# A change to a kernel

A Trainium2 kernel in raw Bass. Each change is traced through the code before it is run; then its result is given, and at the end why.

## The inputs

The reference program's inputs, by name, type and shape:

~~~text
x: float32 [16, 128, 512]
ctx_1024: float32 [16, 128, 256]
fside_BxSx2_0: float32 [16, 128, 2]
L0_attn_W_Q: float32 [16, 512, 128]
L0_attn_b_Q: float32 [16, 128]
L0_attn_W_K: float32 [16, 512, 128]
L0_attn_b_K: float32 [16, 128]
L0_attn_W_V: float32 [16, 512, 128]
L0_attn_b_V: float32 [16, 128]
L0_attn_W_O: float32 [16, 128, 512]
L0_attn_b_O: float32 [512]
L0_xattn_Wq: float32 [512, 512]
L0_xattn_Wkv: float32 [256, 1024]
L0_xattn_Wout: float32 [512, 512]
L0_xattn_bout: float32 [512]
L0_ffn_router_w: float32 [32, 512]
L0_ffn_e_bias: float32 [32]
L0_ffn_W_gate: float32 [32, 512, 256]
L0_ffn_W_up: float32 [32, 512, 256]
L0_ffn_W_down: float32 [32, 256, 512]
L0_ffn_shared_gate: float32 [512, 512]
L0_ffn_shared_up: float32 [512, 512]
L0_ffn_shared_down: float32 [512, 512]
L1_attn_weight_qkv: float32 [1536, 512]
L1_attn_weight_out: float32 [512, 512]
L1_xattn_Wq: float32 [512, 2048]
L1_xattn_Wk: float32 [256, 2048]
L1_xattn_Wv: float32 [256, 2048]
L1_xattn_Wo: float32 [2048, 512]
L1_xattn_gq: float32 [128]
L1_xattn_gk: float32 [128]
L1_ffn_gate_w: float32 [8, 512]
L1_ffn_gate_proj: float32 [8, 352, 512]
L1_ffn_up_proj: float32 [8, 352, 512]
L1_ffn_down_proj: float32 [8, 512, 352]
~~~

## The kernel

This version passes the check below. Parts that the changes do not touch are left out, as marked.

~~~python
from contextlib import ExitStack
import numpy as np
import concourse.bass as bass
from concourse import mybir
from concourse.alu_op_type import AluOpType
F32 = mybir.dt.float32
F32R = mybir.dt.float32r
I32 = mybir.dt.int32
U32 = mybir.dt.uint32
ALU = mybir.AluOpType
ACT = mybir.ActivationFunctionType
AX = mybir.AxisListType
P = 128
D = 512
C = D // P
B = 16
# ... lines 17 to 19 left out
def done(n):
    return n + 1 + LEAD
def landed(n):
    return 16 * (n + 1)
# ... lines 24 to 31 left out
    def sbuf(self, name, shape, dt=F32):
        return self.ctx.enter_context(self.nc.sbuf_tensor(f"{self.name}_{name}", shape, dt))
# ... lines 34 to 36 left out
    def sems(self, *names):
        return [self.sem(n) for n in names]
def head_start(engine, *sems):
    for s in sems:
        engine.sem_inc(s, LEAD)
# ... lines 42 to 49 left out
def wide_attention(nc, name, psum, ident, x_src, x_dst, w_dram, staged, head, rope=None, rms=None, background=None, keep=None, ahead=None, head_ready=False, router=None):
    G, H = 4, 4
    KC = C if rope else w_dram["ctxT"].shape[2]
    KINDS = "qkvo"
    QK = "qk" if rope else "kq"
    with ExitStack() as ctx:
        st = Stage(nc, ctx, name)
        pQ, pK, pV, pA, pB, pS, pP, pO = psum
        rows_of = {"q": C, "k": KC, "v": KC, "o": H}
        raw, raw_in = staged.tile, staged.parts
        RAW = {"q": 0, "k": 1, "v": 2, "o": 0}
        hi = {n: st.sbuf(f"w{n}_hi", [P, rows_of[n], D], F32R) for n in KINDS}
        lo = {n: st.sbuf(f"w{n}_lo", [P, rows_of[n], D], F32R) for n in KINDS}
# ... lines 63 to 108 left out
        c_in, x_in, y_in, ctx_in, b_in, out_st = st.sems("c_in", "x_in", "y_in", "ctx_in", "b_in", "out_st")
        w_hi = {n: st.sem(f"hi_{n}") for n in KINDS}
        w_lo = {n: st.sem(f"lo_{n}") for n in KINDS}
        pe_x, pe_q, pe_k, pe_v = st.sems("pe_x", "pe_q", "pe_k", "pe_v")
        pe_qt, pe_kt, pe_s, pe_pt, pe_z, pe_o = st.sems("pe_qt", "pe_kt", "pe_s", "pe_pt", "pe_z", "pe_o")
# ... lines 114 to 118 left out
        v_y, v_st, v_mv, v_yn = st.sems("v_y", "v_st", "v_mv", "v_yn")
# ... lines 120 to 156 left out
        def _(sp):
            def weights(n, g):
                if g or n == "o":
                    before = {"q": "o", "o": "q"}.get(n, n)
# ... lines 161 to 202 left out
            def store(b):
                if keep is None:
                    sp.wait_ge(v_yn, done(b))
                    sp.dma_start(x_dst[b], yall[:, b, :]).then_inc(out_st, 16)
# ... lines 207 to 220 left out
        def _(act):
# ... lines 222 to 234 left out
            def source(g, b, par):
# ... lines 236 to 239 left out
                copy = nc.scalar.copy(x_hi[:, par], xall[:, b, :])
                if rms:
                    act.wait_ge(ctx_in, landed(u))
                    copy = nc.scalar.copy(s_hi[:, par], src[:])
# ... lines 244 to 292 left out
        def _(pool):
# ... lines 294 to 297 left out
            def source(g, b, par):
                pool.wait_ge(act_hi, done(B * g + b))
                sub = nc.gpsimd.tensor_tensor(x_lo[:, par].rearrange("p c t -> p (c t)"), xall[:, b, :],
                                              x_hi[:, par].rearrange("p c t -> p (c t)").bitcast(F32), ALU.subtract)
                if rms:
                    sub = nc.gpsimd.tensor_tensor(s_lo[:, par], src[:], s_hi[:, par].bitcast(F32), ALU.subtract)
# ... lines 304 to 615 left out
def narrow_attention(nc, name, banks, ident, x_src, x_dst, w_dram, NH, plan, staged, head, rope=False, causal=False, keep=None, router=None, ahead=None, head_ready=False):
    DH = D // NH
    H = 4
    UN = NH // H
    W = 32
    NBLK = NH * W // P
    ROUNDS = NBLK // 4
# ... lines 623 to 626 left out
    SUBS = W // DH
    with ExitStack() as ctx:
        st = Stage(nc, ctx, name)
# ... lines 630 to 632 left out
        KINDS = "qkvo"
        rows_of = {"q": C, "k": KC, "v": KC, "o": C}
        raw = staged.raw if "o" in staged.raw else {**staged.raw, "o": st.sbuf("wo", [P, C, D])[:]}
        hi = {n: st.sbuf(f"w{n}_hi", [P, rows_of[n], D], F32R) for n in KINDS}
        lo = {n: st.sbuf(f"w{n}_lo", [P, rows_of[n], D], F32R) for n in KINDS}
# ... lines 638 to 679 left out
        c_in, x_in, r_in, ctx_in, out_st = st.sems("c_in", "x_in", "r_in", "ctx_in", "out_st")
        w_hi, w_lo = ({n: st.sem(f"{s}_{n}") for n in KINDS} for s in ("hi", "lo"))
        w_in = staged.w_in
        act_sh, g_sl, v_xl, zl = st.sems("act_sh", "g_sl", "v_xl", "zl")
        pe_x, pe_q, pe_k, pe_v, pe_t, pe_s, pe_pt, pe_z0, pe_z1, pe_o = st.sems(
            "pe_x", "pe_q", "pe_k", "pe_v", "pe_t", "pe_s", "pe_pt", "pe_z0", "pe_z1", "pe_o")
        act_x, act_v, act_t, act_e, act_pt, act_zt, act_tab = st.sems("act_x", "act_v", "act_t", "act_e", "act_pt", "act_zt", "act_tab")
        v_q, v_k, v_sm, v_nm, v_low, v_r0, v_r1, v_z0, v_z1, v_y, v_st, v_mv, v_yn, v_tab = st.sems(
# ... lines 688 to 712 left out
        def _(sp):
# ... lines 714 to 730 left out
            def store(b):
                if keep is None:
                    sp.wait_ge(v_yn, done(b))
                    sp.dma_start(x_dst(b), yn[:]).then_inc(out_st, 16)
# ... lines 735 to 1048 left out
        def _(pe):
# ... lines 1050 to 1052 left out
            def turn_x(b):
                first = isinstance(b, int) and b == 0
# ... lines 1055 to 1063 left out
            def project(n, ps, a_hi, a_lo, sem, parts):
                first, behind = parts
# ... lines 1066 to 1096 left out
            def place(s, j):
                r, block_ = s % 4, 4 * (s // 4) + j
                return 4 * block_ + r, slice(W * r, W * r + W), block_
            def scores(w, s, par):
                pe.wait_ge(v_sm if causal else act_e, done(w - 1))
                for j in range(H):
                    for n in range(2):
                        _, rows, blk = place(s + n, j)
# ... lines 1105 to 1114 left out
            def probs_v(u, b, s, par):
# ... lines 1116 to 1121 left out
                for sums in (False, True):
                    for i in range(2):
                        blk, sub = (s + i) % (UN // 2) // SUBS, (s + i) % SUBS
# ... lines 1125 to 1240 left out
        slot(rounds, n, ahead=n < rest - 1)
def following(i, n, ring):
    return (i, n + 1) if n < ring - 1 else (i + 1, 0)
# ... lines 1244 to 1248 left out
        self.x_in = st.sem(f"{name}_first_in")
    def fetch(self, engine):
        engine.dma_start(self.tile[:], self.source).then_inc(self.x_in, 16)
class Staged:
# ... lines 1253 to 1255 left out
    def fetch(self, engine, n, source):
        rows = source.shape[1]
# ... lines 1258 to 1263 left out
        self.raw = places if short else {n: tile[:, i] for i, n in enumerate("qkv")}
# ... lines 1265 to 1269 left out
        self.nc, self.ident, self.xall, self.base, self.first = nc, ident, xall, base, first
# ... lines 1271 to 1277 left out
        self.pe_x, self.pe_g, self.pe_u, self.pe_o = st.sems("pe_x", "pe_g", "pe_u", "pe_o")
        self.act_x, self.act_g, self.v_h, self.v_b = st.sems("act_x", "act_g", "v_h", "v_b")
# ... lines 1280 to 1340 left out
class CappedRouter:
    NE, K, NG, CAP, DROPPED = 32, 4, 8, 80, 80 * 32
    PAIRS = B // 2
    CHOSEN, PLACED = 23, 7
    def __init__(self, nc, st, tri, ones, ident, xall, w_dram, packed, ready):
        self.nc, self.tri, self.ones, self.ident, self.xall, self.w_dram = nc, tri, ones, ident, xall, w_dram
        self.packed, self.ready = packed, ready
        NE, K, NG = self.NE, self.K, self.NG
        self.rw = st.sbuf("rw", [P, C, NE])
        self.iota = st.sbuf("iota", [P, P])
        self.bias = st.sbuf("bias", [P, NE])
        self.limit = st.sbuf("limit", [P, NE])
# ... lines 1353 to 1362 left out
        self.hot, self.sel = st.sbuf("hot", [P, 2, K, NE]), st.sbuf("sel", [P, 2, NE])
        self.carry, self.pos, self.over = st.sbuf("carry", [P, NE]), st.sbuf("pos", [P, 2, NE]), st.sbuf("over", [P, 2, NE])
        self.prod, self.rowf = st.sbuf("prod", [P, 2, K, NE]), st.sbuf("rowf", [P, 2, K])
        self.rows = st.sbuf("rows", [P, B, K], U32)
        self.c_in, self.pe_x, self.pe_l, self.pe_c, self.act_x, self.act_s, self.v_c, self.v_r, self.v_p, self.sent = st.sems(
            "c_in", "pe_x", "pe_l", "pe_c", "act_x", "act_s", "v_c", "v_r", "v_p", "sent")
    def load(self, sp):
        sp.dma_start(self.rw[:], self.w_dram["rw"]).then_inc(self.c_in, 16)
        sp.dma_start(self.iota[:], self.w_dram["iota"]).then_inc(self.c_in, 16)
        sp.dma_start(self.bias[:], self.w_dram["bias"].partition_broadcast(P)).then_inc(self.c_in, 16)
# ... lines 1373 to 1387 left out
    def count(self, pe, p, bank):
        NE = self.NE
        pe.wait_ge(self.v_r, self.chosen(p, 23))
        first, second = self.sel[:, 0], self.sel[:, 1]
# ... lines 1392 to 1406 left out
        vec = self.nc.vector
# ... lines 1408 to 1413 left out
        vec, v_r, NE = self.nc.vector, self.v_r, self.NE
# ... lines 1415 to 1431 left out
        vec, v_r, NE, NG = self.nc.vector, self.v_r, self.NE, self.NG
# ... lines 1433 to 1449 left out
        vec, v_r, NE, K = self.nc.vector, self.v_r, self.NE, self.K
# ... lines 1451 to 1464 left out
    def place(self, dve, p, bank):
        vec, v_p, NE, K = self.nc.vector, self.v_p, self.NE, self.K
        each = [P, 2, NE]
        dve.wait_ge(self.pe_c, done(p))
        vec.tensor_tensor(self.pos[:], bank[:, 2 * NE:4 * NE].rearrange("p (b e) -> p b e", b=2),
                          self.carry[:].unsqueeze(1).to_broadcast(each), ALU.add).then_inc(v_p, 1)
        dve.wait_ge(v_p, self.placed(p, 1))
        vec.tensor_tensor(self.carry[:], bank[:, 4 * NE:5 * NE], self.carry[:], ALU.add).then_inc(v_p, 1)
        vec.tensor_tensor(self.over[:], self.pos[:], self.limit[:].unsqueeze(1).to_broadcast(each), ALU.is_ge).then_inc(v_p, 1)
        dve.wait_ge(v_p, self.placed(p, 3))
        vec.scalar_tensor_tensor(out=self.pos[:], in0=self.over[:], scalar=2.0 * self.DROPPED, in1=self.pos[:],
                                 op0=ALU.mult, op1=ALU.add).then_inc(v_p, 1)
        dve.wait_ge(v_p, self.placed(p, 4))
        vec.tensor_tensor(self.prod[:], self.hot[:], self.pos[:].unsqueeze(2).to_broadcast([P, 2, K, NE]), ALU.mult).then_inc(v_p, 1)
        dve.wait_ge(v_p, self.placed(p, 5))
        vec.tensor_reduce(self.rowf[:], self.prod[:], AX.X, ALU.add).then_inc(v_p, 1)
        dve.wait_ge(v_p, self.placed(p, 6))
        vec.tensor_scalar(self.rows[:, 2 * p:2 * p + 2], self.rowf[:], float(self.DROPPED), None, ALU.min).then_inc(v_p, 1)
# ... lines 1483 to 1489 left out
        self.nc.gpsimd.indirect_dma_start(self.packed, bass.IndirectOffsetOnAxis(ap=self.rows[:, b, k:k + 1], axis=0),
                                          self.xall[:, b, :], None, bounds_check=self.NE * self.CAP - 1,
                                          oob_is_err=False).then_inc(self.sent, 16)
    def weigh(self, dve, v, weight, hot, prod, wt, wsum):
        vec, NE, K = self.nc.vector, self.NE, self.K
        step = Chain(dve, v)
# ... lines 1496 to 1505 left out
def late_routing(nc, name, psum, router, weight, shared, prefetch):
    LAST = router.PAIRS - 1
    with ExitStack() as ctx:
        st = Stage(nc, ctx, name)
        pX, pC = psum[4:6], psum[6]
        part = shared(st)
        hot, prod = (part.base[:, b].rearrange("p (b e) -> p b e", b=B) for b in (B - 2, B - 1))
# ... lines 1513 to 1560 left out
class SpreadRouter:
    K, NE, PAIRS = 2, 8, B // 2
    LOGITS, BEFORE, TOTAL = 0, 16, 32
    def __init__(self, nc, st, tri, ones, ident, xall, w_dram, packed):
        self.nc, self.tri, self.ones, self.ident, self.xall, self.w_dram, self.packed = nc, tri, ones, ident, xall, w_dram, packed
        K, NE = self.K, self.NE
        self.rw = st.sbuf("rw", [P, C, NE])
        self.iota = st.sbuf("iota", [P, P])
# ... lines 1569 to 1572 left out
        self.hot = st.sbuf("hot", [P, K, B, NE])
        self.sel = st.sbuf("sel", [P, 2, NE])
        self.region, self.carry = st.sbuf("region", [P, NE]), st.sbuf("carry", [P, B + 1, NE])
        self.counts = st.sbuf("counts", [P, 2, 2, NE])
        self.pos, self.prod = st.sbuf("pos", [P, 2, NE]), st.sbuf("prod", [P, K, 2, NE])
        self.rowf = st.sbuf("rowf", [P, B, K])
        self.target = st.sbuf("target", [P, B, K], U32)
        self.c_in, self.pe_x, self.pe_l, self.pe_c, self.act_x, self.v_l, self.v_n, self.v_sel, self.v_p, self.v, self.sent = st.sems(
            "c_in", "pe_x", "pe_l", "pe_c", "act_x", "v_l", "v_n", "v_sel", "v_p", "v", "sent")
        self.step = Chain(nc.vector, self.v)
    def load(self, sp):
        sp.dma_start(self.rw[:], self.w_dram["rw"]).then_inc(self.c_in, 16)
        sp.dma_start(self.iota[:], self.w_dram["iota"]).then_inc(self.c_in, 16)
    def turn_x(self, pe, b, bank):
        for c in range(C):
            last = self.nc.tensor.transpose(bank[:, P * c:P * c + P], self.xall[:, b, P * c:P * c + P], self.ident[:])
        last.then_inc(self.pe_x, 1)
# ... lines 1590 to 1602 left out
    def take_x(self, act, b, bank):
        act.wait_ge(self.pe_x, done(b))
        act.wait_ge(self.pe_l, done(b - 2))
        self.nc.scalar.copy(self.xT[:, b % 2], bank[:, :].rearrange("p (c t) -> p c t", c=C)).then_inc(self.act_x, 1)
# ... lines 1607 to 1618 left out
    def select(self, dve, p):
        vec, step, NE, K = self.nc.vector, self.step, self.NE, self.K
        pair, each = slice(2 * p, 2 * p + 2), [P, K, 2, NE]
# ... lines 1622 to 1633 left out
        vec.tensor_tensor(self.sel[:], self.hot[:, 0, pair], self.hot[:, 1, pair], ALU.add).then_inc(self.v_sel, 1)
    def place(self, dve, p):
        vec, step, NE, K = self.nc.vector, self.step, self.NE, self.K
        b, pair = 2 * p, slice(2 * p, 2 * p + 2)
        dve.wait_ge(self.v_n, p + 1)
        for n in range(2):
            step(vec.tensor_tensor(self.carry[:, b + n + 1], self.carry[:, b + n], self.counts[:, 1, n], ALU.add))
        step(vec.tensor_tensor(self.pos[:], self.counts[:, 0], self.carry[:, pair], ALU.add))
        step(vec.tensor_tensor(self.prod[:], self.hot[:, :, pair], self.pos[:].unsqueeze(1).to_broadcast([P, K, 2, NE]), ALU.mult))
        step(vec.tensor_reduce(self.rowf[:, pair].rearrange("p b k -> p k b"), self.prod[:], AX.X, ALU.add))
        vec.tensor_copy(self.target[:, pair], self.rowf[:, pair]).then_inc(self.v_p, 1)
    def send(self, pool, p, n):
        if n == 0:
            pool.wait_ge(self.v_p, p + 1)
# ... lines 1648 to 1676 stand in the diff
                router.send(pool, LAST - 2, n)
            for p in (LAST - 1, LAST):
                for n in range(2 * K):
                    router.send(pool, p, n)
            pool.wait_ge(router.sent, 16 * K * B)
        @block.scalar
        def _(act):
            for n in range(2):
                router.take_x(act, B - 2 + n, pX[n])
            act.wait_ge(v_c, 1)
            nc.scalar.activation(expd[:], apart[:], ACT.Exp).then_inc(act_e, 1)
        @block.vector
        def _(dve):
            vec, step = nc.vector, router.step
# ... lines 1691 to 1698 stand in the diff
            for n in range(2):
                router.take_logits(dve, B - 2 + n, pL[n])
            router.select(dve, LAST)
# ... lines 1702 to 1722 stand in the diff
            step(vec.tensor_scalar(total[:], expd[:], 1.0, None, ALU.add))
            step(vec.reciprocal(weight[:, :, 0], total[:]))
            step(vec.tensor_tensor(weight[:, :, 1], weight[:, :, 0], expd[:], ALU.mult))
        @block.tensor
        def _(pe):
            for n in range(2):
                router.turn_x(pe, B - 2 + n, pX[n])
            router.count(pe, LAST - 1, pC[0])
# ... lines 1731 to 1733 left out
class CappedWeights:
    NE, F, R = 32, 256, 8
# ... lines 1736 to 1741 left out
    def load(self, sp, e, n):
        for t, name in ((self.wg, "wg"), (self.wu, "wu"), (self.wd, "wd")):
            sp.dma_start(t[:, n], self.w_dram[name][e]).then_inc(self.w_in[n], 16)
# ... lines 1745 to 1747 left out
def capped_experts(nc, psum, ident, packed, result, zero, weights, xe, ye):
    NE, CAP, F, R = weights.NE, 80, weights.F, weights.R
    FC = F // P
    with ExitStack() as ctx:
        st = Stage(nc, ctx, "m")
# ... lines 1753 to 1757 left out
        x_in = [st.sem(f"x_in{n}") for n in range(R)]
        y_out = [st.sem(f"y_out{n}") for n in range(2)]
        z_out, pe_x, pe_g, pe_u, pe_o, act_g, act_y, v_x, v_h = st.sems(
# ... lines 1761 to 1763 left out
        def _(sp):
            def load(i, n):
                sp.dma_start(xe[:, n, :], packed[R * i + n]).then_inc(x_in[n], 16)
                if not (isinstance(i, int) and i == 0):
                    weights.load(sp, R * i + n, n)
            def store(i, n):
                sp.wait_ge(act_y, done(R * i + n))
                sp.dma_start(result[0:NE * CAP].rearrange("(e r) d -> e r d", r=CAP)[R * i + n], ye[:, n % 2, :]).then_inc(y_out[n % 2], 16)
            for n in range(2):
                sp.sem_inc(y_out[n], 16)
            for n in range(R):
                load(0, n)
            sp.dma_start(result[NE * CAP:NE * CAP + 1, :], zero[0:1, :]).then_inc(z_out, 16)
            with sp.Fori(0, NE // R - 1) as i:
                for n in range(R):
                    sp.wait_ge(pe_o, done(R * i + n))
# ... lines 1780 to 1784 left out
            for n in range(2):
                sp.wait_ge(y_out[n], landed(NE // 2))
# ... lines 1787 to 1805 left out
        def _(dve):
            head_start(dve, v_x, v_h)
            def take_x(i, n):
                dve.wait_ge(pe_x, done(R * i + n))
                nc.vector.tensor_copy(xT[:, n % 2], pX[n % 2][:, 0:C * CAP].rearrange("p (c t) -> p c t", c=C)).then_inc(v_x, 1)
            def slot(i, n, back=True, ahead=True):
# ... lines 1812 to 1815 left out
                dve.wait_ge(pe_u, done(e))
                nc.vector.tensor_tensor(h[:, n % 2], gate[:, n % 2], pU[n % 2][:, 0:FC * CAP].rearrange("p (c t) -> p c t", c=FC),
                                        ALU.mult).then_inc(v_h, 1)
# ... lines 1819 to 1821 left out
        def _(pe):
            head_start(pe, pe_x, pe_g, pe_u, pe_o)
            def turn_x(i, n):
                pe.wait_ge(x_in[n], landed(i))
                for c in range(C):
                    last = nc.tensor.transpose(pX[n % 2][:, CAP * c:CAP * c + CAP], xe[:, n, P * c:P * c + P], ident[0:CAP, 0:CAP])
                last.then_inc(pe_x, 1)
# ... lines 1829 to 1834 left out
            def down(i, n):
                e = R * i + n
                pe.wait_ge(v_h, done(e))
# ... lines 1838 to 1840 left out
                last.then_inc(pe_o, 1)
            def slot(i, n, back=True, ahead=True):
# ... lines 1843 to 1846 left out
                pe.wait_ge(v_x, done(e))
                pe.wait_ge(act_g, done(e - 2))
                up(pG, wg, n, pe_g)
                pe.wait_ge(v_h, done(e - 2))
# ... lines 1851 to 1856 left out
class RoutedWeights:
    NE, F, FC = 8, 352, 3
    def __init__(self, st, w_dram, expert, tile):
        self.w_dram, self.expert, self.tile = w_dram, expert, tile
        self.shape = {"g": [P, 2, C, self.F], "u": [P, 2, C, self.F], "d": [P, 2, self.FC, D]}
        self.raw = {k: st.sbuf(f"w{k}", self.shape[k]) for k in "gud"}
        self.gate_in, self.up_in, self.d_in = ([st.sem(f"{s}{w}") for w in range(2)] for s in ("gate_in", "up_in", "d_in"))
        self.xe = st.sbuf("xe", [P, 4, D])
# ... lines 1865 to 1885 stand in the diff
    with ExitStack() as ctx:
        st = Stage(nc, ctx, "n")
        pX, pH, pG, pU, pO = psum[0], psum[1], psum[2:4], psum[4:6], psum[6:8]
        shape, raw = weights.shape, weights.raw
        hi = {k: st.sbuf(f"w{k}_hi", shape[k], F32R) for k in "gud"}
        lo = {k: st.sbuf(f"w{k}_lo", shape[k], F32R) for k in "gud"}
        x_hi, x_lo = (st.sbuf(n, [P, 2, C, P], F32R) for n in ("x_hi", "x_lo"))
        gate = st.sbuf("gate", [P, 2, F])
        h = st.sbuf("h", [P, 2, F])
        h_hi, h_lo = (st.sbuf(n, [P, 2, FC, P], F32R) for n in ("h_hi", "h_lo"))
        ye = st.sbuf("ye", [P, R, D])
# ... lines 1897 to 1908 stand in the diff
                sp.wait_ge(v_y, done(R * i + n))
# ... lines 1910 to 1936 stand in the diff
            def take_x(i, n):
                act.wait_ge(pe_x, done(R * i + n))
                act.wait_ge(pe_u, done(R * i + n - 2))
                nc.scalar.copy(x_hi[:, n % 2], pX[:, :]).then_inc(act_x, 1)
            def take_h(i, n):
                act.wait_ge(pe_h, done(R * i + n))
# ... lines 1943 to 1970 stand in the diff
            in_turns(act, slot, ROUNDS, R, REST)
            take_h(*LAST)
# ... lines 1973 to 1996 stand in the diff
                                        ALU.subtract).then_inc(v_x, 1)
            def take_h(i, n):
                dve.wait_ge(act_h, done(R * i + n))
                nc.vector.tensor_tensor(h_lo[:, n % 2, 0:2], pH[:, 0:2 * P].rearrange("p (c t) -> p c t", c=2),
                                        h_hi[:, n % 2, 0:2].bitcast(F32), ALU.subtract)
                nc.vector.tensor_tensor(h_lo[0:rows[2], n % 2, 2], pH[0:rows[2], 2 * P:3 * P],
                                        h_hi[0:rows[2], n % 2, 2].bitcast(F32), ALU.subtract).then_inc(v_hl, 1)
            def take_y(i, n):
# ... lines 2005 to 2030 stand in the diff
            split_gate(0, 0)
            split_up(0, 0)
            in_turns(dve, slot, ROUNDS, R, REST)
            take_h(*LAST)
            take_y(*LAST)
        @block.tensor
        def _(pe):
            head_start(pe, pe_x, pe_g, pe_u, pe_h, pe_o)
            def turn_x(i, n):
                pe.wait_ge(x_in[n], landed(i))
                pe.wait_ge(v_x, done(R * i + n - 1))
                for c in range(C):
                    last = nc.tensor.transpose(pX[:, P * c:P * c + P], xe[:, n, P * c:P * c + P], ident[:])
                last.then_inc(pe_x, 1)
            def turn_h(i, n):
                pe.wait_ge(v_h, done(R * i + n))
                pe.wait_ge(v_hl, done(R * i + n - 1))
                for f in range(FC):
                    last = nc.tensor.transpose(pH[0:rows[f], P * f:P * f + P], h[:, n % 2, P * f:P * f + rows[f]], ident[:])
                last.then_inc(pe_h, 1)
# ... lines 2051 to 2083 stand in the diff
            turn_x(0, 0)
            in_turns(pe, slot, ROUNDS, R, REST)
            turn_h(*LAST)
            down(*LAST)
def combine(nc, name, base, result, rows, weight, x_dst, K, shared=None, ahead=None):
    R = 4
    with ExitStack() as ctx:
        st = Stage(nc, ctx, name)
# ... lines 2092 to 2100 left out
        g_in, y_out = ([st.sem(f"{s}{n}") for n in range(R)] for s in ("g_in", "y_out"))
        g_c, g_ve, g_rs, v_k, v_acc, v_st, v_mv, v_yn = st.sems("g_c", "g_ve", "g_rs", "v_k", "v_acc", "v_st", "v_mv", "v_yn")
# ... lines 2103 to 2117 left out
        def _(sp):
            for n in range(R):
                sp.sem_inc(y_out[n], 16)
            def store(i, n):
                sp.wait_ge(v_yn, done(R * i + n))
                sp.dma_start(x_dst[R * i + n], yn[:, n, :]).then_inc(y_out[n], 16)
# ... lines 2124 to 2128 left out
            for n in range(R):
                sp.wait_ge(y_out[n], landed(B // R))
        @block.gpsimd
        def _(pool):
# ... lines 2133 to 2136 left out
            def gather(b):
                n = b % R
                pool.wait_ge(v_acc, done(b - R))
                for k in range(K):
                    nc.gpsimd.indirect_dma_start(got[:, n, k, :], None, result,
                                                 bass.IndirectOffsetOnAxis(ap=rows[:, b, k:k + 1], axis=0)).then_inc(g_in[n], 16)
# ... lines 2143 to 2155 left out
        def _(dve):
            head_start(dve, v_k, v_acc, v_st, v_mv, v_yn)
            def tile(i, n, shared_last=False):
# ... lines 2159 to 2168 left out
                if shared_last:
                    dve.wait_ge(part.pe_o, done(b - part.first))
# ... lines 2171 to 2177 left out
            def normed(i, n):
                dve.wait_ge(g_rs, done(R * i + n))
                dve.wait_ge(y_out[n], landed(i))
                nc.vector.tensor_scalar(yn[:, n], acc[:, n], mv[:, n, 0:1], rstd[:, n:n + 1], ALU.subtract, ALU.mult).then_inc(v_yn, 1)
            if shared:
                head_start(dve, part.v_h, part.v_b)
                b = 0
                for k in range(part.COUNT + 1):
# ... lines 2186 to 2190 left out
                    while b < until:
                        if part.first <= b < B - 1:
                            dve.wait_ge(part.v_b, done(b - part.first))
# ... lines 2194 to 2200 left out
            with dve.Fori(0, B // R - 1) as i:
                for n in range(1, R):
                    tile(i, n)
                    normed(i, n - 1)
                tile(i + 1, 0)
                normed(i, R - 1)
            for n in range(1, R):
# ... lines 2208 to 2221 stand in the diff
        st = Stage(nc, ctx, "all")
        banks = ctx.enter_context(nc.psum_tensor("bank", [P, 8, 512], F32))
        psum = [banks[:, n, :] for n in range(8)]
        ident, tri, ones = (st.sbuf(n, [P, P]) for n in ("ident", "tri", "ones"))
        zero = st.sbuf("zero", [P, D])
        tile = st.sbuf("staged", [P, 3, C, D])
        c_in, packed_out, g_z = st.sems("c_in", "packed_out", "g_z")
# ... lines 2229 to 2235 left out
        with nc.Block() as block:
            @block.sync
            def _(sp):
                sp.dma_start(ident[:], c["ident"]).then_inc(c_in, 16)
# ... lines 2240 to 2249 left out
        def zero_rows(sp, v):
            for packed in (packed1, packed2):
# ... lines 2252 to 2254 left out
                sp.dma_start(part, zero[0:r].unsqueeze(1).to_broadcast([r, n, D])).then_inc(packed_out, 16)
# ... lines 2256 to 2268 left out
        with ExitStack() as moe:
            sc = Stage(nc, moe, "moe1")
# ... lines 2271 to 2275 left out
            base, weight = sc.sbuf("base", [P, B, D]), sc.sbuf("weight", [P, B, 4])
# ... lines 2277 to 2279 left out
            with ExitStack() as routed:
                weights = CappedWeights(Stage(nc, routed, "cw"), w)
                late_routing(nc, "cd", psum, router, weight, some(0, EARLY), weights.load_first)
                capped_experts(nc, psum, ident, packed1.rearrange("(e r) d -> e r d", r=80), result1, zero, weights,
                               base[0:80, B - weights.R:B], base[0:80, EARLY:EARLY + 2])
            combine(nc, "cc", base, result1, router.rows, weight, x2, 4, some(EARLY, B - EARLY), staged_d.fetch)
        narrow_attention(nc, "d", banks, ident, lambda b: steps[0][b], lambda b: steps[1][b], of("d_"), 16, PLAN_4, staged_d, head_d, causal=True, ahead=fetch_e)
        with ExitStack() as moe:
            sc = Stage(nc, moe, "moe2")
            xall = sc.sbuf("xall", [P, B, D])
            w = of("f_")
# ... lines 2291 to 2301 stand in the diff
    ang = np.outer(np.arange(P, dtype=np.float32), inv).astype(np.float32)
    c, s = np.cos(ang), np.sin(ang)
    cos, sin = np.concatenate([c, c], 1), np.concatenate([-s, s], 1)
    scale = np.float32(1.0 / np.sqrt(128.0))
    return {"cosq": cos * scale, "sinq": sin * scale, "cosk": cos, "sink": sin}
# ... lines 2307 to 2354 left out
def layout_moe(i):
# ... lines 2356 to 2358 left out
    iota = np.ascontiguousarray(np.broadcast_to(np.arange(P, dtype=np.float32), (P, P)))
# ... lines 2360 to 2382 left out
~~~

## The check

Each version is built for the chip and then run in the instruction-level simulator with its race detector on. The run must end, and the outputs must be finite and agree with the reference within bounds. A version can fail by a data race, a semaphore race, a deadlock, NaN or inf, wrong values, a read of memory that it has not written, or a refusal by the build. The simulator fills memory that was never written with NaN and refuses most reads of bytes that still belong to an earlier tile.

## Change 1, to the kernel above

~~~diff
--- before.py
+++ after.py
@@ -1648,29 +1648,30 @@
         b, k = 2 * p + n // self.K, n % self.K
         self.nc.gpsimd.indirect_dma_start(self.packed, bass.IndirectOffsetOnAxis(ap=self.target[:, b, k:k + 1], axis=0), self.xall[:, b, :],
                                           None, bounds_check=self.NE * REGION - 1, oob_is_err=False).then_inc(self.sent, 16)
-def end_of_routing(nc, name, psum, router, weight, rows, weights, NP):
-    K, NE, PAIR, LAST = router.K, router.NE, 2 * P, router.PAIRS - 1
+def end_of_routing(nc, name, psum, router, weight, rows, weights, NT):
+    K, NE, PER, LAST = router.K, router.NE, REGION // P, router.PAIRS - 1
     hot, rowf, carry, region, iota = router.hot, router.rowf, router.carry, router.region, router.iota
     with ExitStack() as ctx:
         st = Stage(nc, ctx, name)
         pX, pL, pC = psum[0:2], psum[2:4], psum[4:6]
         pos, prod = st.sbuf("pos", [P, B, K]), st.sbuf("prod", [P, K, B, NE])
         apart, expd, total = st.sbuf("apart", [P, B]), st.sbuf("expd", [P, B]), st.sbuf("total", [P, B])
-        limit, full = st.sbuf("limit", [P, NE, NE]), st.sbuf("full", [P, NE, NE])
+        limit, full = st.sbuf("limit", [P, NE, PER]), st.sbuf("full", [P, NE, PER])
         upto, summed = st.sbuf("upto", [P, NE, NE]), st.sbuf("summed", [P, NE, NE])
-        npair, first = st.sbuf("npair", [P, NE]), st.sbuf("first", [P, NE + 1])
-        past, before = st.sbuf("past", [P, NP, NE]), st.sbuf("before", [P, NP, NE])
-        texp, tsum = st.sbuf("texp", [P, NP]), st.sbuf("tsum", [P, NP])
+        ntile, first = st.sbuf("ntile", [P, NE]), st.sbuf("first", [P, NE + 1])
+        past, before = st.sbuf("past", [P, NT, NE]), st.sbuf("before", [P, NT, NE])
+        texp, tsum = st.sbuf("texp", [P, NT]), st.sbuf("tsum", [P, NT])
         act_e, v_c, tabled = st.sems("act_e", "v_c", "tabled")
         block = ctx.enter_context(nc.Block())
         @block.sync
         def _(sp):
             sp.wait_ge(tabled, 2)
-            for w in range(2):
-                weights.load(sp, weights.number(sp, 0, w), w)
-                if w == 0:
+            for n in range(4):
+                if n < 2:
+                    weights.load(sp, weights.number(sp, n), n)
+                if n == 0:
                     sp.wait_ge(router.sent, 16 * K * B)
-                weights.load_x(sp, router.packed.rearrange("(t r) d -> t r d", r=P), weights.place(sp, 0, w), w)
+                weights.load_x(sp, router.packed.rearrange("(t r) d -> t r d", r=P), weights.place(sp, n), n)
         @block.gpsimd
         def _(pool):
             for n in (2, 3):
@@ -1691,8 +1692,9 @@
             router.take_counts(dve, LAST - 1, pC[0])
             router.place(dve, LAST - 1)
             each = [P, NE, NE]
-            step(vec.tensor_scalar(limit[:], iota[:, 0:NE].unsqueeze(1).to_broadcast(each), float(PAIR), None, ALU.mult))
-            step(vec.tensor_tensor(limit[:], limit[:], region[:].unsqueeze(2).to_broadcast(each), ALU.add))
+            tiles = [P, NE, PER]
+            step(vec.tensor_scalar(limit[:], iota[:, 0:PER].unsqueeze(1).to_broadcast(tiles), float(P), None, ALU.mult))
+            step(vec.tensor_tensor(limit[:], limit[:], region[:].unsqueeze(2).to_broadcast(tiles), ALU.add))
             step(vec.tensor_tensor(upto[:], iota[:, 0:NE].unsqueeze(2).to_broadcast(each), iota[:, 0:NE].unsqueeze(1).to_broadcast(each),
                                    ALU.is_ge))
             step(vec.memset(first[:, 0:1], 0.0))
@@ -1702,21 +1704,21 @@
             vec.tensor_tensor(apart[:], router.top[:, :, 1], router.top[:, :, 0], ALU.subtract).then_inc(v_c, 1)
             router.take_counts(dve, LAST, pC[1])
             router.place(dve, LAST)
-            step(vec.tensor_tensor(full[:], carry[:, B].unsqueeze(2).to_broadcast(each), limit[:], ALU.is_gt))
-            step(vec.tensor_reduce(npair[:], full[:], AX.X, ALU.add))
-            step(vec.tensor_tensor(summed[:], upto[:], npair[:].unsqueeze(1).to_broadcast(each), ALU.mult))
+            step(vec.tensor_tensor(full[:], carry[:, B].unsqueeze(2).to_broadcast(tiles), limit[:], ALU.is_gt))
+            step(vec.tensor_reduce(ntile[:], full[:], AX.X, ALU.add))
+            step(vec.tensor_tensor(summed[:], upto[:], ntile[:].unsqueeze(1).to_broadcast(each), ALU.mult))
             step(vec.tensor_reduce(first[:, 1:NE + 1], summed[:], AX.X, ALU.add))
-            step(vec.tensor_tensor(past[:], iota[:, 0:NP].unsqueeze(2).to_broadcast([P, NP, NE]),
-                                   first[:, 1:NE + 1].unsqueeze(1).to_broadcast([P, NP, NE]), ALU.is_ge))
+            step(vec.tensor_tensor(past[:], iota[:, 0:NT].unsqueeze(2).to_broadcast([P, NT, NE]),
+                                   first[:, 1:NE + 1].unsqueeze(1).to_broadcast([P, NT, NE]), ALU.is_ge))
             step(vec.tensor_reduce(texp[:], past[:], AX.X, ALU.add))
             vec.tensor_scalar(weights.expert[:], texp[:], float(NE - 1), None, ALU.min).then_inc(tabled, 1)
-            step(vec.tensor_tensor(before[:], past[:], npair[:].unsqueeze(1).to_broadcast([P, NP, NE]), ALU.mult))
+            step(vec.tensor_tensor(before[:], past[:], ntile[:].unsqueeze(1).to_broadcast([P, NT, NE]), ALU.mult))
             step(vec.tensor_reduce(tsum[:], before[:], AX.X, ALU.add))
-            step(vec.tensor_tensor(tsum[:], iota[:, 0:NP], tsum[:], ALU.subtract))
-            step(vec.scalar_tensor_tensor(out=tsum[:], in0=texp[:], scalar=float(REGION // PAIR), in1=tsum[:], op0=ALU.mult, op1=ALU.add))
-            vec.tensor_scalar(weights.tile[:], tsum[:], 2.0, float(NE * REGION // P - 2), ALU.mult, ALU.min).then_inc(tabled, 1)
-            step(vec.scalar_tensor_tensor(out=npair[:], in0=first[:, 0:NE], scalar=float(PAIR), in1=region[:], op0=ALU.mult, op1=ALU.subtract))
-            step(vec.tensor_tensor(prod[:], hot[:], npair[:].unsqueeze(1).unsqueeze(1).to_broadcast([P, K, B, NE]), ALU.mult))
+            step(vec.tensor_tensor(tsum[:], iota[:, 0:NT], tsum[:], ALU.subtract))
+            step(vec.scalar_tensor_tensor(out=tsum[:], in0=texp[:], scalar=float(PER), in1=tsum[:], op0=ALU.mult, op1=ALU.add))
+            vec.tensor_scalar(weights.tile[:], tsum[:], float(NE * PER - 1), None, ALU.min).then_inc(tabled, 1)
+            step(vec.scalar_tensor_tensor(out=ntile[:], in0=first[:, 0:NE], scalar=float(P), in1=region[:], op0=ALU.mult, op1=ALU.subtract))
+            step(vec.tensor_tensor(prod[:], hot[:], ntile[:].unsqueeze(1).unsqueeze(1).to_broadcast([P, K, B, NE]), ALU.mult))
             step(vec.tensor_reduce(pos[:].rearrange("p b k -> p k b"), prod[:], AX.X, ALU.add))
             step(vec.tensor_tensor(rows[:], rowf[:], pos[:], ALU.add))
             dve.wait_ge(act_e, 1)
@@ -1865,21 +1867,19 @@
         self.x_in = [st.sem(f"x_in{n}") for n in range(4)]
     def each_down(self, t, w):
         return t[:, w, 0:2], t[0:self.F - 2 * P, w, 2]
-    def place(self, sp, i, w):
-        return sp.value_load(self.tile[0:1, bass.ds(2 * i + w, 1)], min_val=0, max_val=self.NE * REGION // P - 2)
-    def load_x(self, sp, packed, t, w):
-        for n in (2 * w, 2 * w + 1):
-            sp.dma_start(self.xe[:, n, :], packed[t + n % 2]).then_inc(self.x_in[n], 16)
-    def number(self, sp, i, w):
-        return sp.value_load(self.expert[0:1, bass.ds(2 * i + w, 1)], min_val=0, max_val=self.NE - 1)
+    def place(self, sp, t):
+        return sp.value_load(self.tile[0:1, bass.ds(t, 1)], min_val=0, max_val=self.NE * REGION // P - 1)
+    def load_x(self, sp, packed, place, n):
+        sp.dma_start(self.xe[:, n, :], packed[place]).then_inc(self.x_in[n], 16)
+    def number(self, sp, t):
+        return sp.value_load(self.expert[0:1, bass.ds(t, 1)], min_val=0, max_val=self.NE - 1)
     def load(self, sp, e, w):
         sp.dma_start(self.raw["g"][:, w], self.w_dram["wg"][e]).then_inc(self.gate_in[w], 16)
         sp.dma_start(self.raw["u"][:, w], self.w_dram["wu"][e]).then_inc(self.up_in[w], 16)
         for part, name in zip(self.each_down(self.raw["d"], w), ("wd01", "wd2")):
             sp.dma_start(part, self.w_dram[name][e]).then_inc(self.d_in[w], 16)
-def routed_experts(nc, psum, ident, packed, result, weights, NP):
+def routed_experts(nc, psum, ident, packed, result, weights, NT):
     F, FC, R = weights.F, weights.FC, 4
-    NT = 2 * NP
     ROUNDS, REST = NT // R, NT % R
     LAST = (ROUNDS, REST - 1) if REST else (ROUNDS - 1, R - 1)
     rows = [P, P, F - 2 * P]
@@ -1897,12 +1897,10 @@
         xe, x_in = weights.xe, weights.x_in
         y_out = [st.sem(f"y_out{n}") for n in range(R)]
         gate_in, up_in, d_in, each_down = weights.gate_in, weights.up_in, weights.d_in, weights.each_down
-        act_gate, act_d, v_gate, v_up, g_u, g_d = st.sems("act_gate", "act_d", "v_gate", "v_up", "g_u", "g_d")
+        act_gate, act_d, v_gate, v_up, v_d, g_u, g_d = st.sems("act_gate", "act_d", "v_gate", "v_up", "v_d", "g_u", "g_d")
         pe_x, pe_g, pe_u, pe_h, pe_o, act_x, act_g, act_h, v_x, v_y, v_h, v_hl = st.sems(
             "pe_x", "pe_g", "pe_u", "pe_h", "pe_o", "act_x", "act_g", "act_h", "v_x", "v_y", "v_h", "v_hl")
         block = ctx.enter_context(nc.Block())
-        def later(i, n):
-            return (i, n + 2) if n < 2 else (i + 1, n - 2)
         @block.sync
         def _(sp):
             def store(i, n):
@@ -1910,27 +1908,31 @@
                 sp.dma_start(result.rearrange("(t r) d -> t r d", r=P)[R * i + n], ye[:, n, :]).then_inc(y_out[n], 16)
             for n in range(R):
                 sp.sem_inc(y_out[n], 16)
-            def refill(i, w):
-                e, t = weights.number(sp, i + 1, w), weights.place(sp, i + 1, w)
-                sp.wait_ge(pe_x, done(R * i + 2 * w + 1))
-                weights.load_x(sp, packed, t, w)
-                sp.wait_ge(v_gate, done(2 * i + w))
-                sp.wait_ge(g_u, done(2 * i + w))
-                sp.wait_ge(g_d, done(2 * i + w))
-                weights.load(sp, e, w)
-                for n in (2 * w, 2 * w + 1):
+            def refill(i, n, weighted=True, x=True):
+                t = R * i + n
+                if weighted:
+                    number = weights.number(sp, t + 2)
+                if x:
+                    place = weights.place(sp, t + 4)
+                    sp.wait_ge(pe_x, done(t))
+                    weights.load_x(sp, packed, place, n % R)
+                if weighted:
+                    for split in (v_gate, g_u, g_d, v_d):
+                        sp.wait_ge(split, done(t))
+                    weights.load(sp, number, n % 2)
+            for n in range(2):
+                refill(0, n)
+            ahead = (NT - 6) // R
+            with sp.Fori(0, ahead) as i:
+                for n in range(R):
+                    refill(i, n + 2)
                     store(i, n)
-            with sp.Fori(0, ROUNDS - 1) as i:
-                for w in range(2):
-                    refill(i, w)
-            for w in range(REST // 2):
-                refill(ROUNDS - 1, w)
-            for n in range(REST, R):
-                store(ROUNDS - 1, n)
-            for n in range(REST):
-                store(ROUNDS, n)
+            for t in range(R * ahead, NT):
+                if t + 4 < NT:
+                    refill(0, t + 2, x=t + 6 < NT)
+                store(t // R, t % R)
             for n in range(R):
-                sp.wait_ge(y_out[n], landed(ROUNDS + (n < REST)))
+                sp.wait_ge(y_out[n], landed(ROUNDS - 1 + (n < REST)))
         @block.scalar
         def _(act):
             head_start(act, act_x, act_g, act_h, act_gate, act_d)
@@ -1943,28 +1945,28 @@
                 act.wait_ge(pe_o, done(R * i + n - 2))
                 nc.scalar.copy(h_hi[:, n % 2, 0:2], pH[:, 0:2 * P])
                 nc.scalar.copy(h_hi[0:rows[2], n % 2, 2], pH[0:rows[2], 2 * P:3 * P]).then_inc(act_h, 1)
-            def split_gate(i, w):
-                act.wait_ge(gate_in[w], landed(i))
-                act.wait_ge(pe_g, done(R * i + 2 * w - 3))
-                nc.scalar.copy(hi["g"][:, w], raw["g"][:, w]).then_inc(act_gate, 1)
-            def split_d(i, w):
-                act.wait_ge(d_in[w], 32 * (i + 1))
-                act.wait_ge(pe_o, done(R * i + 2 * w - 3))
-                first, second = zip(each_down(hi["d"], w), each_down(raw["d"], w))
+            def split_gate(i, n):
+                act.wait_ge(gate_in[n % 2], landed(R // 2 * i + n // 2))
+                act.wait_ge(pe_g, done(R * i + n - 2))
+                nc.scalar.copy(hi["g"][:, n % 2], raw["g"][:, n % 2]).then_inc(act_gate, 1)
+            def split_d(i, n):
+                act.wait_ge(d_in[n % 2], 32 * (R // 2 * i + n // 2 + 1))
+                act.wait_ge(pe_o, done(R * i + n - 2))
+                first, second = zip(each_down(hi["d"], n % 2), each_down(raw["d"], n % 2))
                 nc.scalar.copy(*first)
                 nc.scalar.copy(*second).then_inc(act_d, 1)
             def slot(i, n, back=True, ahead=True):
                 t = R * i + n
                 if ahead:
                     take_x(*following(i, n, R))
+                    split_gate(*following(i, n, R))
                 act.wait_ge(pe_g, done(t))
                 act.wait_ge(v_h, done(t - 2))
                 nc.scalar.activation(gate[:, n % 2], pG[n % 2][:, 0:F], ACT.Silu).then_inc(act_g, 1)
                 if back:
                     take_h(*preceding(i, n, R))
-                next_pair = (i, 1) if n < 2 else (i + 1, 0)
-                if not (isinstance(i, int) and later(i, n) > LAST):
-                    (split_gate if n % 2 == 0 else split_d)(*next_pair)
+                if ahead:
+                    split_d(*following(i, n, R))
             take_x(0, 0)
             split_gate(0, 0)
             split_d(0, 0)
@@ -1973,24 +1975,23 @@
         @block.gpsimd
         def _(pool):
             head_start(pool, g_u, g_d)
-            def split_up(i, w):
-                pool.wait_ge(v_up, done(2 * i + w))
-                nc.gpsimd.tensor_tensor(lo["u"][:, w], raw["u"][:, w], hi["u"][:, w].bitcast(F32), ALU.subtract).then_inc(g_u, 1)
-            def split_d(i, w):
-                pool.wait_ge(act_d, done(2 * i + w))
-                for n, (o, x, y) in enumerate(zip(*(each_down(t["d"], w) for t in (lo, raw, hi)))):
-                    sub = nc.gpsimd.tensor_tensor(o, x, y.bitcast(F32), ALU.subtract)
-                sub.then_inc(g_d, 1)
+            def split_up(i, n):
+                pool.wait_ge(v_up, done(R * i + n))
+                nc.gpsimd.tensor_tensor(lo["u"][:, n % 2], raw["u"][:, n % 2], hi["u"][:, n % 2].bitcast(F32), ALU.subtract).then_inc(g_u, 1)
+            def split_d(i, n):
+                pool.wait_ge(act_d, done(R * i + n))
+                o, x, y = (each_down(t["d"], n % 2)[0] for t in (lo, raw, hi))
+                nc.gpsimd.tensor_tensor(o, x, y.bitcast(F32), ALU.subtract).then_inc(g_d, 1)
             with pool.Fori(0, ROUNDS) as i:
-                for w in range(2):
-                    split_up(i, w)
-                    split_d(i, w)
-            for w in range(REST // 2):
-                split_up(ROUNDS, w)
-                split_d(ROUNDS, w)
+                for n in range(R):
+                    split_up(i, n)
+                    split_d(i, n)
+            for n in range(REST):
+                split_up(ROUNDS, n)
+                split_d(ROUNDS, n)
         @block.vector
         def _(dve):
-            head_start(dve, v_x, v_y, v_h, v_hl, v_gate, v_up)
+            head_start(dve, v_x, v_y, v_h, v_hl, v_gate, v_up, v_d)
             def take_x(i, n):
                 dve.wait_ge(act_x, done(R * i + n))
                 nc.vector.tensor_tensor(x_lo[:, n % 2], pX[:, :].rearrange("p (c t) -> p c t", c=C), x_hi[:, n % 2].bitcast(F32),
@@ -2005,26 +2006,29 @@
                 dve.wait_ge(pe_o, done(R * i + n))
                 dve.wait_ge(y_out[n], landed(i))
                 nc.vector.tensor_copy(ye[:, n, :], pO[n % 2][:, :]).then_inc(v_y, 1)
-            def split_gate(i, w):
-                dve.wait_ge(act_gate, done(2 * i + w))
-                nc.vector.tensor_tensor(lo["g"][:, w], raw["g"][:, w], hi["g"][:, w].bitcast(F32), ALU.subtract).then_inc(v_gate, 1)
-            def split_up(i, w):
-                dve.wait_ge(up_in[w], landed(i))
-                dve.wait_ge(pe_u, done(R * i + 2 * w - 3))
-                nc.vector.tensor_copy(hi["u"][:, w], raw["u"][:, w]).then_inc(v_up, 1)
+            def split_gate(i, n):
+                dve.wait_ge(act_gate, done(R * i + n))
+                nc.vector.tensor_tensor(lo["g"][:, n % 2], raw["g"][:, n % 2], hi["g"][:, n % 2].bitcast(F32), ALU.subtract).then_inc(v_gate, 1)
+            def split_up(i, n):
+                dve.wait_ge(up_in[n % 2], landed(R // 2 * i + n // 2))
+                dve.wait_ge(pe_u, done(R * i + n - 2))
+                nc.vector.tensor_copy(hi["u"][:, n % 2], raw["u"][:, n % 2]).then_inc(v_up, 1)
+            def split_d(i, n):
+                dve.wait_ge(act_d, done(R * i + n))
+                o, x, y = (each_down(t["d"], n % 2)[1] for t in (lo, raw, hi))
+                nc.vector.tensor_tensor(o, x, y.bitcast(F32), ALU.subtract).then_inc(v_d, 1)
             def slot(i, n, back=True, ahead=True):
                 t = R * i + n
                 if ahead:
                     take_x(*following(i, n, R))
-                if n % 2 and not (isinstance(i, int) and later(i, n) > LAST):
-                    split_gate(*((i, 1) if n == 1 else (i + 1, 0)))
+                    split_up(*following(i, n, R))
+                    split_gate(*following(i, n, R))
                 if back:
                     take_h(*preceding(i, n, R))
+                split_d(i, n)
                 dve.wait_ge(act_g, done(t))
                 dve.wait_ge(pe_u, done(t))
                 nc.vector.tensor_tensor(h[:, n % 2], gate[:, n % 2], pU[n % 2][:, 0:F], ALU.mult).then_inc(v_h, 1)
-                if n % 2 == 0 and not (isinstance(i, int) and later(i, n) > LAST):
-                    split_up(*((i, 1) if n == 0 else (i + 1, 0)))
                 if back:
                     take_y(*preceding(i, n, R))
             take_x(0, 0)
@@ -2051,33 +2055,31 @@
             def up(ps, k, n, sem):
                 for c in range(C):
                     last = split_product(nc, ps[n % 2][:, 0:F], x_hi[:, n % 2, c, :], x_lo[:, n % 2, c, :],
-                                         hi[k][:, n // 2, c, :], lo[k][:, n // 2, c, :], start=c == 0, stop=c == C - 1)
+                                         hi[k][:, n % 2, c, :], lo[k][:, n % 2, c, :], start=c == 0, stop=c == C - 1)
                 last.then_inc(sem, 1)
             def down(i, n):
                 t = R * i + n
                 pe.wait_ge(v_hl, done(t))
-                if n % 2 == 0:
-                    pe.wait_ge(g_d, done(2 * i + n // 2))
+                pe.wait_ge(g_d, done(t))
+                pe.wait_ge(v_d, done(t))
                 pe.wait_ge(v_y, done(t - 2))
                 for f in range(FC):
                     r = rows[f]
                     last = split_product(nc, pO[n % 2][:, :], h_hi[0:r, n % 2, f, :], h_lo[0:r, n % 2, f, :],
-                                         hi["d"][0:r, n // 2, f, :], lo["d"][0:r, n // 2, f, :], start=f == 0, stop=f == FC - 1)
+                                         hi["d"][0:r, n % 2, f, :], lo["d"][0:r, n % 2, f, :], start=f == 0, stop=f == FC - 1)
                 last.then_inc(pe_o, 1)
             def slot(i, n, back=True, ahead=True):
                 t = R * i + n
                 if ahead:
                     turn_x(*following(i, n, R))
                 pe.wait_ge(v_x, done(t))
-                if n % 2 == 0:
-                    pe.wait_ge(v_gate, done(2 * i + n // 2))
+                pe.wait_ge(v_gate, done(t))
                 pe.wait_ge(act_g, done(t - 2))
                 up(pG, "g", n, pe_g)
                 if back:
                     turn_h(*preceding(i, n, R))
                 pe.wait_ge(v_h, done(t - 2))
-                if n % 2 == 0:
-                    pe.wait_ge(g_u, done(2 * i + n // 2))
+                pe.wait_ge(g_u, done(t))
                 up(pU, "u", n, pe_u)
                 if back:
                     down(*preceding(i, n, R))
@@ -2208,14 +2210,14 @@
                 tile(B // R - 1, n)
                 normed(B // R - 1, n - 1)
             normed(B // R - 1, R - 1)
-NP2 = (2 * B * P + 8 * (2 * P - 1)) // (2 * P)
+NT2 = (2 * B * P + 8 * (P - 1)) // P
 REGION = B * P
 def decoder(nc, x, ctxT, c, out):
     def scratch(name, rows):
         return nc.dram_tensor(name, [rows, D], F32, kind="Internal").ap()
     x1, x2, x3 = (scratch(f"x{n}", B * P).rearrange("(b p) d -> b p d", p=P) for n in range(1, 4))
     packed1, result1 = scratch("packed1", 32 * 80), scratch("result1", 32 * 80 + 1)
-    packed2, result2 = scratch("packed2", 8 * REGION), scratch("result2", NP2 * 2 * P)
+    packed2, result2 = scratch("packed2", 8 * REGION), scratch("result2", NT2 * P)
     def of(prefix):
         return {n[2:]: a for n, a in c.items() if n.startswith(prefix)}
     with ExitStack() as ctx:
@@ -2291,11 +2293,11 @@
             router = SpreadRouter(nc, sc, tri, ones, ident, xall, w, packed2)
             wide_attention(nc, "e", psum, ident, x3, None, {**of("e_"), "ctxT": ctxT}, staged_e, head_e, rms=True, keep=xall, router=router)
             weight, rows = sc.sbuf("weight", [P, B, 2]), sc.sbuf("rows", [P, B, 2], U32)
-            expert, tile = (sc.sbuf(n, [P, NP2], I32) for n in ("expert", "tile"))
+            expert, tile = (sc.sbuf(n, [P, NT2], I32) for n in ("expert", "tile"))
             with ExitStack() as routed:
                 weights = RoutedWeights(Stage(nc, routed, "nw"), w, expert, tile)
-                end_of_routing(nc, "r", psum, router, weight, rows, weights, NP2)
-                routed_experts(nc, psum, ident, packed2.rearrange("(t r) d -> t r d", r=P), result2, weights, NP2)
+                end_of_routing(nc, "r", psum, router, weight, rows, weights, NT2)
+                routed_experts(nc, psum, ident, packed2.rearrange("(t r) d -> t r d", r=P), result2, weights, NT2)
             combine(nc, "fc", xall, result2, rows, weight, out, 2)
 def rope_tables():
     inv = (np.float32(1.0) / np.power(np.float32(10000.0), np.arange(0, 128, 2, dtype=np.float32) / np.float32(128))).astype(np.float32)
~~~

### Trace

1. Hunks in the diff's order.
- `end_of_routing`: `NT`, `PER`; `limit`/`full` become [P, 8, PER]; `past`, `before`, `texp`, `tsum` change size; the SP part issues two weight loads and four x loads.
- Its vector part: the limit table steps by `P`, `weights.tile` counts tiles, and `rows` is offset by `first * P - region`.
- `RoutedWeights`: `place`, `load_x`, `number` are indexed by a single tile t.
- `routed_experts`: adds `v_d`, drops `later`; changes the SP refill/store order and the final `y_out` waits; weights are split once per tile on ACT, Pool and DVE; PE indexes weights by `n % 2` and waits for every tile.
- `decoder`: `NT2`, the size of `result2`, the tables' width.

2. Constants. `NT2 = (4096 + 8*127) // 128 = 5112 // 128 = 39`. `ROUNDS = 9`, `REST = 3`, `LAST = (9, 2)`. `PER = 2048 // 128 = 16`. The worst tile total over eight experts is floor((4096 + 1016)/128) = 39, so the table is long enough. `result2` has 4992 rows, and tile 38 ends exactly there.

3. Tables. `full` tests `carry[:, B] > region + 128*j` for j = 0..15, which counts the ceiling of tiles per expert. `tile = texp*16 + (t - tiles before)`, capped at 127, within `max_val = 8*2048//128 - 1 = 127`. An unused tile has texp 8, giving expert 7 and tile 127. All writes are chained by `step`, and both tables increment `tabled`; SP waits for 2. Each growing table adds about 0.5 KiB or less per partition.

4. Does the SP refill cover every tile once? `refill(0,0)` and `refill(0,1)` load weights 2, 3 and x 4, 5. `ahead = 33 // 4 = 8`. In the loop at i=0, `refill(0,2)` loads weights 4, x 6 into `xe` slot 2; at i=7, n=3, `refill(7,5)` has t=33, weights 35, x 37 into slot 1. The tail runs t = 32..38: t=32 refills 34 (weights 36, x 38 into slot 2), t=33 and 34 load weights 37 and 38 without x. Weights 0..38 and x 0..38 are each loaded once, with parity and slot matching.

5. Is raw weight memory refilled too early? Raw g is read by ACT, then DVE (`v_gate` after `act_gate`); raw u by DVE, then Pool (`g_u` after `v_up`); raw d by ACT, then by Pool on part 0 (`g_d`) and DVE on part 1 (`v_d`). `for split in (v_gate, g_u, g_d, v_d)` waits for all of them at done(t) before weights t+2 land in the same half. Closed there.

6. Is hi/lo overwritten early? For tile t, `split_gate` waits `pe_g` done(t-2), `split_up` waits `pe_u` done(t-2), and ACT's `split_d` waits `pe_o` done(t-2). The lo writers follow these through `act_gate`, `v_up` and `act_d`. The load counts also match: tile t=4i+n is load number 2i + n//2 of its half, so `landed(R // 2 * i + n // 2)` is exact, and `d_in` takes 32 per load.

7. Can PE read a split that is not ready? `v_gate` done(t) precedes `up(pG...)`, `g_u` done(t) precedes `up(pU...)` (`v_up` lies behind it), and `g_d` and `v_d` done(t) precede `down`. `act_d` lies behind both. Nothing is missing.

8. Could the new waits form a cycle? At a middle tile t=10, weights 12 need `v_d(10)`, produced in DVE slot 10. That slot first needs `act_x(11)`, `act_gate(11)` (ACT slot 10), `pe_u(9)` (PE slot 9), and `act_h(9)`, from ACT slot 10 before its `split_d(11)`. The first consumers of weights 12 are ACT slot 11 and, for raw u, DVE slot 11. `split_d(11)` on ACT needs `pe_o(9)`, from PE slot 10, whose `down(9)` needs `v_hl(9)`, written in DVE slot 10 after `act_h(9)`; that is already available. Pool's `split_up(11)` follows `split_d(10)`, whose `act_d(10)` is from ACT slot 9. SP's `store(t)` follows `refill(t+2)`, while `v_y(t)` comes in slot t+1, and the reuse of `ye` slot t happens in slot t+5. At the first trip, prologues supply tile 0 splits and `head_start` includes `v_d`. At the end, `ahead` is false for tile 38. No cycle is seen. The body of `in_turns` is mostly left out; its last printed line is `slot(rounds, n, ahead=n < rest - 1)`, which suits a rest of 3.

9. Final store waits. SP seeds each semaphore: `for n in range(R): sp.sem_inc(y_out[n], 16)`. Each store adds 16.
- n=0: tiles 0,4,...,36 are 10 stores, so the total is 16 + 160 = 176. n=1 and n=2 are the same (37 and 38 are last).
- n=3: tiles 3,...,35 are 9 stores, total 160.
The new wait is `landed(ROUNDS - 1 + (n < REST))`: for n<3, landed(9) = 160; for n=3, landed(8) = 144. Each is one store short.

10. Does the removed form confirm this? Before, NT was 46: ROUNDS 11, REST 2. For n=0 there were 12 stores plus the seed, 208, and `landed(12)` = 208. `capped_experts` waits `landed(NE // 2)` = 272 for 16 stores plus a seed, and `combine` waits landed(4) = 80 for 4 stores plus a seed. All cover the last store. The `- 1` is therefore a real shortfall, not a changed numbering: the seed is untouched.

11. Does another wait cover stores 35..38? DVE's `take_y` waits `y_out[n] >= landed(i)`: for tile 38, i=9, this needs 160, meaning the store of tile 34. Nobody waits for 176. The stores of tiles 35, 36, 37 and 38 can thus be in flight when SP finishes its block. The Trainium skill's DMA page says the full completion increment is what shows that data has landed, and that neither queue nor engine orders a dependent DMA. The block's own closing code is not printed.

12. Who touches those bytes next? `combine(nc, "fc", xall, result2, rows, weight, out, 2)` gathers rows of `result2` from Pool with `indirect_dma_start(got..., result, ...)`. No printed line ties it to those stores. The stores also read `ye` in SBUF, released with the stage. `result2` rows 4480..4991 are the unprotected write.

13. Weighing. The table arithmetic, refill schedule and per-tile splits hold. The one fault is the final wait, certain on every schedule because 160/144 is reached without the last stores. It should appear as unordered access to `result2`. A semaphore complaint about pending `y_out` increments is possible but depends on unseen release code; wrong values would be a consequence only. The forecast is a data race.

Verdict before the run: it fails with a data race (chance of passing: 6 in 100).

### Result

The version failed with a semaphore race.

~~~text
SemaphoreRace: Pool (I-24119) clears semaphore 145:n_y_out0 from 176 to 0 but is not ordered after these increments of it, which may then land after it:
  SP (I-22924) (incremented it to 176)
~~~

## Trying a fix

Step 9 found it: the seed of 16 and ten stores take `n_y_out0` to 176, but `landed(ROUNDS - 1 + (n < REST))` is `landed(9)`, 160. The increment to 176 by SP (I-22924) is therefore covered by no wait when Pool (I-24119) clears semaphore 145. The same line leaves slots 1, 2 and 3 one store short.

~~~diff
--- before.py
+++ after.py
@@ -1933,5 +1933,5 @@
                 store(t // R, t % R)
             for n in range(R):
-                sp.wait_ge(y_out[n], landed(ROUNDS - 1 + (n < REST)))
+                sp.wait_ge(y_out[n], landed(ROUNDS + (n < REST)))
         @block.scalar
         def _(act):
~~~

With `ROUNDS` 9 and `REST` 3 the waits become `landed(10)` = 176 for slots 0 to 2 and `landed(9)` = 160 for slot 3, exactly the seed plus every store. No count is unreachable, so no deadlock arises from them. Steps 4 to 8 found the refills, splits and table sizes consistent. What remains is a second fault hidden by this stop, perhaps in left-out lines or in values, which weighs little. Chance of passing: 90 in 100.

The patched version passed the check.

The run confirms that waiting for the seed and every store closes the reported fault, and nothing further showed; the patched version was not run on a chip. The patch cures it: SP now waits for stores 35 to 38, which the program needs in any case. It restores only the argument of the final wait, keeps the single-tile scheme, and gives up no part of the change. No other printed place needs mending. The table sizes were checked in steps 2 and 3 of the trace, not in steps 4 to 8.

## Why change 1 failed

A semaphore may be cleared only when every earlier increment of it is ordered before the clear; the rule comes from the message. Before the change, the same final wait without the `- 1` gave that order.

A chip is exposed too: the Trainium skill's DMA page says that only the full increment shows that the data has landed, and no printed line otherwise holds `combine`'s gather behind the last stores.

The trace in hindsight. Steps 9 to 11 found the line and its numbers correctly. Step 13 went wrong in its last sentence, "The forecast is a data race." It named the semaphore complaint as possible, but assumed that the data access would be met first.

The semaphores are made by `st.sem` inside `with ExitStack() as ctx`, and the check lists "a semaphore race" among the failures. The stage that owns `y_out` ends before `combine` gathers anything, so a clear at its end precedes that gather. That the release clears the semaphore is not itself printed, so this was the likelier order rather than a certain one.

The run stopped at the semaphore race, so it does not show whether the data race on `result2` from step 12 would have been reported next. The patched version, whose wait covers all stores, passes without one.

To carry over. When a loop's trip count, a seed or a final wait changes, recount seed plus stores per semaphore against the last wait. If nothing orders every earlier increment before the semaphore is cleared, the clear itself is a fault, and it can be reported before any later reader of the data.
